# Weight load and hi/lo split of the DCN ranker: full-size landing buffers, in-place low halves, and separate activation and embedding buffers

A Trainium2 kernel in raw Bass, reviewed for correctness before it was run.

## The reference

~~~python
import numpy as np
import jax
import jax.numpy as jnp
def _softmax(x, axis=-1):
    return jax.nn.softmax(x, axis=axis)
def _gelu(x):
    return jax.nn.gelu(x, approximate=True)
def _silu(x):
    return jax.nn.silu(x)
def _sigmoid(x):
    return jax.nn.sigmoid(x)
def _layernorm(x, axis=-1, eps=1e-05):
    m = jnp.mean(x, axis=axis, keepdims=True)
    v = jnp.var(x, axis=axis, keepdims=True)
    return (x - m) / jnp.sqrt(v + eps)
def _scatter_add(tgt, idx, src, axis=0):
    return tgt.at[idx].add(src)
def _segment_sum(src, seg, n):
    return jax.ops.segment_sum(src, seg, n)
kernel_name = 'mk_rec_standalone_d1_rec_r8_72999e'
def setup_inputs(seed: int=0):
    np.random.seed(seed)
    _w = jnp.asarray
    def _rec_inputs():
        import jax
        import jax.numpy as jnp
        _rk = jax.random.key(seed)
        r_ids = jnp.stack([jax.random.randint(jax.random.fold_in(jax.random.fold_in(_rk, 1), 0), (2048,), 449, 999945, jnp.int32), jax.random.randint(jax.random.fold_in(jax.random.fold_in(_rk, 1), 1), (2048,), 18, 999839, jnp.int32), jax.random.randint(jax.random.fold_in(jax.random.fold_in(_rk, 1), 2), (2048,), 611, 999903, jnp.int32), jax.random.randint(jax.random.fold_in(jax.random.fold_in(_rk, 1), 3), (2048,), 200, 999716, jnp.int32), jax.random.randint(jax.random.fold_in(jax.random.fold_in(_rk, 1), 4), (2048,), 1, 999701, jnp.int32), jax.random.randint(jax.random.fold_in(jax.random.fold_in(_rk, 1), 5), (2048,), 64, 999919, jnp.int32), jax.random.randint(jax.random.fold_in(jax.random.fold_in(_rk, 1), 6), (2048,), 28, 999409, jnp.int32), jax.random.randint(jax.random.fold_in(jax.random.fold_in(_rk, 1), 7), (2048,), 49, 999881, jnp.int32), jax.random.randint(jax.random.fold_in(jax.random.fold_in(_rk, 1), 8), (2048,), 81, 999921, jnp.int32), jax.random.randint(jax.random.fold_in(jax.random.fold_in(_rk, 1), 9), (2048,), 341, 999959, jnp.int32), jax.random.randint(jax.random.fold_in(jax.random.fold_in(_rk, 1), 10), (2048,), 145, 999885, jnp.int32), jax.random.randint(jax.random.fold_in(jax.random.fold_in(_rk, 1), 11), (2048,), 1564, 999830, jnp.int32), jax.random.randint(jax.random.fold_in(jax.random.fold_in(_rk, 1), 12), (2048,), 427, 999549, jnp.int32), jax.random.randint(jax.random.fold_in(jax.random.fold_in(_rk, 1), 13), (2048,), 331, 999050, jnp.int32), jax.random.randint(jax.random.fold_in(jax.random.fold_in(_rk, 1), 14), (2048,), 3, 999906, jnp.int32), jax.random.randint(jax.random.fold_in(jax.random.fold_in(_rk, 1), 15), (2048,), 62, 999689, jnp.int32), jax.random.randint(jax.random.fold_in(jax.random.fold_in(_rk, 1), 16), (2048,), 30, 999653, jnp.int32), jax.random.randint(jax.random.fold_in(jax.random.fold_in(_rk, 1), 17), (2048,), 574, 999883, jnp.int32), jax.random.randint(jax.random.fold_in(jax.random.fold_in(_rk, 1), 18), (2048,), 275, 999449, jnp.int32), jax.random.randint(jax.random.fold_in(jax.random.fold_in(_rk, 1), 19), (2048,), 6, 999437, jnp.int32), jax.random.randint(jax.random.fold_in(jax.random.fold_in(_rk, 1), 20), (2048,), 171, 999767, jnp.int32), jax.random.randint(jax.random.fold_in(jax.random.fold_in(_rk, 1), 21), (2048,), 782, 999991, jnp.int32), jax.random.randint(jax.random.fold_in(jax.random.fold_in(_rk, 1), 22), (2048,), 11, 999726, jnp.int32), jax.random.randint(jax.random.fold_in(jax.random.fold_in(_rk, 1), 23), (2048,), 276, 999500, jnp.int32), jax.random.randint(jax.random.fold_in(jax.random.fold_in(_rk, 1), 24), (2048,), 29, 999909, jnp.int32), jax.random.randint(jax.random.fold_in(jax.random.fold_in(_rk, 1), 25), (2048,), 42, 124982, jnp.int32)], axis=1)
        return r_ids
    r_ids = _rec_inputs()
    def _L0_rec_setup():
        import jax, jax.numpy as jnp
        import numpy as np
        B, F, E, H = (512, 26, 64, 125000)
        D = F * E
        key = jax.random.key(seed)
        ks = jax.random.split(key, 12)
        s = 0.02
        return {'ids': jax.random.randint(ks[0], (B, F), 0, H), 'emb': jax.random.normal(ks[1], (H, E), jnp.float32) * s, 'cross_w': jax.random.normal(ks[2], (3, D), jnp.float32) * s, 'cross_b': jnp.zeros((3, D), jnp.float32), 'w1': jax.random.normal(ks[3], (D, 1024), jnp.float32) * s, 'b1': jnp.zeros((1024,), jnp.float32), 'w2': jax.random.normal(ks[4], (1024, 512), jnp.float32) * s, 'b2': jnp.zeros((512,), jnp.float32), 'w3': jax.random.normal(ks[5], (512, 256), jnp.float32) * s, 'b3': jnp.zeros((256,), jnp.float32), 'out_w': jax.random.normal(ks[6], (D + 256, 1), jnp.float32) * s, 'out_b': jnp.zeros((), jnp.float32)}
    _L0_rec_all = _L0_rec_setup()
    _L0_rec_in = {k: v for k, v in _L0_rec_all.items() if k in ('emb', 'cross_w', 'cross_b', 'w1', 'b1', 'w2', 'b2', 'w3', 'b3', 'out_w', 'out_b')}
    del _L0_rec_all
    return {'r_ids': r_ids, 'L0_rec_emb': _L0_rec_in['emb'], 'L0_rec_cross_w': _L0_rec_in['cross_w'], 'L0_rec_cross_b': _L0_rec_in['cross_b'], 'L0_rec_w1': _L0_rec_in['w1'], 'L0_rec_b1': _L0_rec_in['b1'], 'L0_rec_w2': _L0_rec_in['w2'], 'L0_rec_b2': _L0_rec_in['b2'], 'L0_rec_w3': _L0_rec_in['w3'], 'L0_rec_b3': _L0_rec_in['b3'], 'L0_rec_out_w': _L0_rec_in['out_w'], 'L0_rec_out_b': _L0_rec_in['out_b']}
def reference(r_ids, L0_rec_emb, L0_rec_cross_w, L0_rec_cross_b, L0_rec_w1, L0_rec_b1, L0_rec_w2, L0_rec_b2, L0_rec_w3, L0_rec_b3, L0_rec_out_w, L0_rec_out_b):
    import jax
    import jax.numpy as jnp
    def _L0_rec_ref(ids, emb, cross_w, cross_b, w1, b1, w2, b2, w3, b3, out_w, out_b):
        import jax, jax.numpy as jnp
        import numpy as np
        B, F, E, H = (512, 26, 64, 125000)
        D = F * E
        x0 = emb[ids].reshape(ids.shape[0], -1)
        x = x0
        for i in range(cross_w.shape[0]):
            s = x @ cross_w[i]
            x = x0 * s[:, None] + cross_b[i] + x
        h = jax.nn.relu(x0 @ w1 + b1)
        h = jax.nn.relu(h @ w2 + b2)
        h = jax.nn.relu(h @ w3 + b3)
        logit = jnp.concatenate([x, h], axis=1) @ out_w + out_b
        return jax.nn.sigmoid(logit)
    y = _L0_rec_ref(r_ids, L0_rec_emb, L0_rec_cross_w, L0_rec_cross_b, L0_rec_w1, L0_rec_b1, L0_rec_w2, L0_rec_b2, L0_rec_w3, L0_rec_b3, L0_rec_out_w, L0_rec_out_b)
    return y
_drawn_inputs = setup_inputs
def setup_inputs(seed=0):
    import zlib
    import numpy as np
    out = dict(_drawn_inputs(seed))
    spreads = {'L0_rec_cross_b': (0.0, 0.8),
     'L0_rec_b1': (0.0, 0.8),
     'L0_rec_b2': (0.0, 0.8),
     'L0_rec_b3': (0.0, 0.494)}
    factors = {'L0_rec_emb': 8.0,
     'L0_rec_cross_w': 8.0,
     'L0_rec_w1': 8.0,
     'L0_rec_w2': 8.0,
     'L0_rec_w3': 8.0}
    for name, (base, spread) in spreads.items():
        noise = np.random.default_rng([zlib.crc32(name.encode()), seed]).standard_normal(out[name].shape)
        drawn = base * np.exp(spread * noise) if base else spread * noise
        out[name] = jnp.asarray(drawn.astype(out[name].dtype))
    for name, factor in factors.items():
        out[name] = (out[name] * factor).astype(out[name].dtype)
    return out
~~~

## The kernel before

This version passed the check below.

~~~python
import concourse.bass as bass
from concourse import mybir
from contextlib import ExitStack
def dcn_ranker_kernel(nc, r_ids, emb, cross_w, cross_b, w1, b1, w2, b2, w3, b3, out_w, out_b, out):
    F32 = mybir.dt.float32
    F32R = mybir.dt.float32r
    I32 = mybir.dt.int32
    ALU = mybir.AluOpType
    ACT = mybir.ActivationFunctionType
    P = 128
    B, F = r_ids.shape
    H, E = emb.shape
    D = F * E
    N1, N2, N3 = w1.shape[1], w2.shape[1], w3.shape[1]
    CROSS = cross_w.shape[0]
    TILES = B // P
    K1, K2, K3 = D // P, N1 // P, N2 // P
    VECS = CROSS + 1
    W1C = N1 + VECS
    FPK = P // E
    SIZES = [4, 4, 3, 2]
    NG = len(SIZES)
    GROUPS = [list(range(sum(SIZES[:g]), sum(SIZES[:g + 1]))) for g in range(NG)]
    assert sum(SIZES) == K1
    LAST_SIZES = [4, 4, 2, 1, 1, 1]
    LAST_GROUPS = [list(range(sum(LAST_SIZES[:g]), sum(LAST_SIZES[:g + 1]))) for g in range(len(LAST_SIZES))]
    assert sum(LAST_SIZES) == K1
    def groups(t):
        return LAST_GROUPS if t == TILES - 1 else GROUPS
    FIRST = GROUPS[0][-1] * FPK + FPK
    FINAL = LAST_GROUPS[3][0] * FPK
    assert FIRST % 8 == 0
    def checked(t, f):
        if t == 0:
            return f >= FIRST
        return f % 8 == 1 or t == TILES - 1 and f >= FINAL
    def fields(ks):
        return range(ks[0] * FPK, (ks[-1] + 1) * FPK)
    cut = -(-W1C // 3)
    cut += cut % 2
    PIECES = [(0, cut), (cut, W1C - (W1C - cut) // 2), (W1C - (W1C - cut) // 2, W1C)]
    assert all((b - a) % 2 == 0 and 256 <= b - a <= 512 for a, b in PIECES)
    HB = N1 // P // 2
    assert N1 % P == 0 and N2 == 4 * P and N3 <= 512 and NG % 2 == 0 and HB * P <= 512
    STAGE = N1
    W2K, W3K = STAGE // N2, STAGE // N3
    LOADS = [("w1", k, 1) for k in range(K1)]
    LOADS += [("w2", k, W2K) for k in range(0, K2, W2K)]
    LOADS += [("w3", k, W3K) for k in range(0, K3, W3K)]
    SLOTS = 4
    FREED = [8, 9]
    SLOT = [n % SLOTS if n <= FREED[1] else 2 + n % 2 for n in range(len(LOADS))]
    BEFORE = [max((m for m in range(n) if SLOT[m] == SLOT[n]), default=None) for n in range(len(LOADS))]
    USE = [sum(SLOT[m] == SLOT[n] for m in range(n + 1)) for n in range(len(LOADS))]
    SPLITS = [range(0, 6), range(6, 10), range(10, 13), range(13, len(LOADS))]
    assert GROUPS[1][-1] * P + P == STAGE and FREED == [max(n for n in range(len(LOADS)) if SLOT[n] == i) for i in range(2)]
    assert all(GROUPS[g][-1] < SPLITS[g].stop for g in range(NG))
    ctx = ExitStack()
    with ctx:
        def sb(name, shape, dt=F32):
            return ctx.enter_context(nc.sbuf_tensor(name, shape, dt))
        def pb(name):
            return ctx.enter_context(nc.psum_tensor(name, [P, 512], F32))
        def sem(name):
            return ctx.enter_context(nc.semaphore(name))
        w1_hi, w1_lo = sb("w1_hi", [P, K1, W1C], F32R), sb("w1_lo", [P, K1, W1C], F32R)
        w2_hi, w2_lo = sb("w2_hi", [P, K2, N2], F32R), sb("w2_lo", [P, K2, N2], F32R)
        w3_hi, w3_lo = sb("w3_hi", [P, K3, N3], F32R), sb("w3_lo", [P, K3, N3], F32R)
        stage = sb("stage", [P, SLOTS, STAGE])
        h1, h2, h3 = stage[:, 2, :], stage[:, 3, 0:N2], stage[:, 3, N2:N2 + N3]
        b1_rows, b2_rows, b3_rows = sb("b1_rows", [P, N1]), sb("b2_rows", [P, N2]), sb("b3_rows", [P, N3])
        out_w_rows = sb("out_w_rows", [P, N3])
        out_b_rows = sb("out_b_rows", [P, 1])
        x_raw = sb("x_raw", [P, D])
        assert 2 * STAGE >= D
        x_buf = [x_raw[:, :], stage[:, 0:2, :].rearrange("p s c -> p (s c)")]
        xT_hi, xT_lo = sb("xT_hi", [P, K1, P], F32R), sb("xT_lo", [P, K1, P], F32R)
        h1T_hi, h1T_lo = sb("h1T_hi", [P, K2, P], F32R), sb("h1T_lo", [P, K2, P], F32R)
        h2T_hi, h2T_lo = sb("h2T_hi", [P, K3, P], F32R), sb("h2T_lo", [P, K3, P], F32R)
        end_row = sb("end_row", [P, E])
        ids = sb("ids", [P, TILES * F], I32)
        idx = sb("idx", [P, TILES * F], I32)
        assert 2 * TILES * F <= N1
        clamped, wrap = b1_rows[:, 0:TILES * F], b1_rows[:, TILES * F:2 * TILES * F]
        VR = (2 * CROSS + 1) * K1
        vec_rows = sb("vec_rows", [VR, P])
        vec_cols = sb("vec_cols", [P, VR])
        identity = sb("identity", [P, P])
        ones = sb("ones", [P, P])
        bias_sums = sb("bias_sums", [P, CROSS, K1])
        products = sb("products", [P, K1])
        sums, partials = sb("sums", [P, CROSS]), sb("partials", [P, CROSS])
        consts = sb("consts", [P, CROSS])
        dots = sb("dots", [P, TILES, VECS])
        h3_dots = sb("h3_dots", [P, TILES])
        scale = sb("scale", [P, TILES])
        term = sb("term", [P, TILES])
        logits = sb("logits", [P, TILES])
        result = sb("result", [P, TILES])
        table = sb("table", [P, 1])
        l1_bank = [pb(f"l1_bank{i}") for i in range(3)]
        l2_bank = pb("l2_bank")
        x_bank = [pb(f"x_bank{i}") for i in range(2)]
        h_bank = [pb(f"h_bank{i}") for i in range(2)]
        l3_bank = h_bank[1]
        H1_LAST = [h_bank[0], x_bank[0], h_bank[1], x_bank[1]]
        QB = K2 // len(H1_LAST)
        NH = N2 // 2
        L2_LAST, H2_LAST = [l2_bank, l1_bank[0]], [h_bank[0], x_bank[0]]
        HI_BANK = [l2_bank, h_bank[1], h_bank[0]]
        HALF = STAGE // 2
        def halves(n):
            return [(2 * n + i, slice(i * HALF, (i + 1) * HALF)) for i in range(2)]
        ids_loaded = sem("ids_loaded")
        end_row_loaded = sem("end_row_loaded")
        buf_filled = [sem(f"buf_filled{b}") for b in range(2)]
        vecs_loaded = sem("vecs_loaded")
        rows_loaded = sem("rows_loaded")
        stage_loaded = [sem(f"stage_loaded{i}") for i in range(SLOTS)]
        hi_staged = sem("hi_staged")
        hi_split = sem("hi_split")
        weights_split = sem("weights_split")
        identity_set = sem("identity_set")
        ones_set = sem("ones_set")
        vecs_transposed = sem("vecs_transposed")
        vec_cols_ready = sem("vec_cols_ready")
        cross_hi_ready = sem("cross_hi_ready")
        cross_ready = sem("cross_ready")
        partials_ready = sem("partials_ready")
        consts_summed = sem("consts_summed")
        consts_ready = sem("consts_ready")
        gathered = [[sem(f"gathered{b}_{g}") for g in range(NG)] for b in range(2)]
        gathered_last = [sem(f"gathered_last{g}") for g in range(len(LAST_GROUPS))]
        idx_ready = sem("idx_ready")
        x_transposed = sem("x_transposed")
        xT_hi_ready = sem("xT_hi_ready")
        xT_ready = sem("xT_ready")
        l1_done = sem("l1_done")
        h1_ready = sem("h1_ready")
        dots_ready = sem("dots_ready")
        h1_transposed = sem("h1_transposed")
        h1T_hi_ready = sem("h1T_hi_ready")
        h1T_ready = sem("h1T_ready")
        l2_done = sem("l2_done")
        h2_ready = sem("h2_ready")
        h2_transposed = sem("h2_transposed")
        h2T_hi_ready = sem("h2T_hi_ready")
        h2T_ready = sem("h2T_ready")
        l3_done = sem("l3_done")
        h3_ready = sem("h3_ready")
        h3_read = sem("h3_read")
        chained = sem("chained")
        logits_ready = sem("logits_ready")
        result_ready = sem("result_ready")
        stored = sem("stored")
        block = ctx.enter_context(nc.Block())
        @block.sync
        def _(sync):
            sync.dma_start(ids[:, :], r_ids.rearrange("(p t) f -> p (t f)", p=P)).then_inc(ids_loaded, 16)
            for n, (name, k, m) in enumerate(LOADS):
                if BEFORE[n] is not None:
                    sync.wait_ge(weights_split, 2 * (BEFORE[n] + 1))
                    sync.wait_ge(hi_split, BEFORE[n] + 1)
                src = {"w1": w1, "w2": w2, "w3": w3}[name][k * P:(k + m) * P, :]
                dst = stage[:, SLOT[n], :]
                if m > 1:
                    src = src.rearrange("(m p) c -> p m c", m=m)
                    dst = dst.rearrange("p (m c) -> p m c", m=m)
                sync.dma_start(dst, src).then_inc(stage_loaded[SLOT[n]], 16)
                if n == K1 - 1:
                    sync.wait_ge(idx_ready, 2)
                    for rows, vec in ((b1_rows, b1), (b2_rows, b2), (b3_rows, b3), (out_w_rows, out_w[D:D + N3, 0]), (out_b_rows, out_b)):
                        sync.dma_start(rows[:, :], vec.rearrange("(o n) -> o n", o=1).broadcast_to([P, rows.shape[1]])).then_inc(rows_loaded, 16)
            sync.wait_ge(result_ready, 1)
            sync.dma_start(out[:, 0].rearrange("(p t) -> p t", p=P), result[:, :]).then_inc(stored, 16)
            sync.wait_ge(stored, 16)
        @block.gpsimd
        def _(pool):
            pool.memset(identity[:, :], 0.0).then_inc(identity_set, 1)
            pool.wait_ge(identity_set, 1)
            pool.affine_select(out=identity[:, :], in_=identity[:, :], compare_op=ALU.not_equal, fill=1.0,
                               base=0, pattern=[[-1, P]], channel_multiplier=1).then_inc(identity_set, 1)
            pool.memset(ones[:, :], 1.0).then_inc(ones_set, 1)
            last_id = pool.to_reg(H - 1)
            for t in range(TILES):
                for g, ks in enumerate(groups(t)):
                    if t == 0:
                        pool.wait_ge(idx_ready, 1 if g == 0 else 2)
                    if t > 0 or g > 0:
                        pool.wait_ge(buf_filled[t % 2], NG * (t // 2) + g + t % 2)
                    landed = gathered_last[g] if t == TILES - 1 else gathered[t % 2][g]
                    for f in fields(ks):
                        dst = x_buf[t % 2][:, f * E:(f + 1) * E]
                        rows = bass.IndirectOffsetOnAxis(ap=idx[:, t * F + f:t * F + f + 1], axis=0)
                        if checked(t, f):
                            pool.indirect_dma_start(out=dst, out_offset=None, in_=emb, in_offset=rows,
                                                    bounds_check=last_id, oob_is_err=False).then_inc(landed, 16)
                        else:
                            pool.indirect_dma_start(out=dst, out_offset=None, in_=emb, in_offset=rows).then_inc(landed, 16)
        @block.scalar
        def _(act):
            act.dma_start(vec_rows[0:CROSS * K1, :], cross_w.rearrange("v (k p) -> (v k) p", p=P)).then_inc(vecs_loaded, 16)
            act.dma_start(vec_rows[CROSS * K1:VECS * K1, :],
                          out_w[0:D, 0].rearrange("(k p) -> k p", p=P)).then_inc(vecs_loaded, 16)
            act.dma_start(vec_rows[VECS * K1:VR, :], cross_b.rearrange("v (k p) -> (v k) p", p=P)).then_inc(vecs_loaded, 16)
            act.dma_start(end_row[:, :], emb[H - 1:H, :].broadcast_to([P, E])).then_inc(end_row_loaded, 16)
            act.wait_ge(ones_set, 1)
            act.activation(table[:, :], ones[:, 0:1], ACT.Sigmoid)
            def split_hi(n):
                name, k, m = LOADS[n]
                act.wait_ge(stage_loaded[SLOT[n]], 16 * USE[n])
                dst = {"w1": w1_hi, "w2": w2_hi, "w3": w3_hi}[name][:, k:k + m, 0:STAGE // m]
                src = stage[:, SLOT[n], :].rearrange("p (m c) -> p m c", m=m)
                act.activation(dst, src, ACT.Copy).then_inc(hi_split, 1)
                act.wait_ge(hi_split, n + 1)
                for i, cols in halves(n):
                    if i >= len(HI_BANK):
                        act.wait_ge(weights_split, i - len(HI_BANK) + 1)
                    bank = HI_BANK[i % len(HI_BANK)][:, 0:HALF]
                    if m == 1:
                        hi = dst[:, 0, cols]
                    else:
                        hi, bank = dst[:, (i % 2) * m // 2:(i % 2 + 1) * m // 2, :], bank.rearrange("p (m c) -> p m c", m=m // 2)
                    act.activation(bank, hi.bitcast(F32), ACT.Copy).then_inc(hi_staged, 1)
            def fill(t, g):
                fs = [f for f in fields(groups(t)[g]) if checked(t, f)]
                step = fs[1] - fs[0] if len(fs) > 1 else 1
                assert fs == list(range(fs[0], fs[-1] + 1, step))
                act.activation(x_buf[t % 2][:, 0:D].rearrange("p (f e) -> p f e", e=E)[:, fs[0]:fs[-1] + 1:step, :],
                               end_row[:, :].rearrange("p (o e) -> p o e", o=1).broadcast_to([P, len(fs), E]),
                               ACT.Copy).then_inc(buf_filled[t % 2], 1)
            def x_hi(t, g):
                act.wait_ge(x_transposed, NG * t + g + 1)
                ks = groups(t)[g]
                act.activation(xT_hi[:, ks[0]:ks[-1] + 1, :].rearrange("p k b -> p (k b)"),
                               x_bank[g % 2][:, 0:len(ks) * P], ACT.Copy).then_inc(xT_hi_ready, 1)
                if t + 2 < TILES:
                    for i, later in enumerate(groups(t + 2)):
                        if (ks[0] if g else 0) <= later[-1] <= ks[-1]:
                            fill(t + 2, i)
            def h1_hi(t):
                for half in range(2):
                    act.wait_ge(h1_transposed, 2 * t + half + 1)
                    act.activation(h1T_hi[:, half * HB:(half + 1) * HB, :].rearrange("p k b -> p (k b)"),
                                   h_bank[half][:, 0:HB * P], ACT.Relu).then_inc(h1T_hi_ready, 1)
            def h2_hi(t):
                act.wait_ge(h2_transposed, t + 1)
                act.activation(h2T_hi[:, :, :].rearrange("p k b -> p (k b)"), h_bank[0][:, 0:K3 * P],
                               ACT.Relu).then_inc(h2T_hi_ready, 1)
            def h2_hi_last(t):
                for half, bank in enumerate(H2_LAST):
                    act.wait_ge(h2_transposed, t + half + 1)
                    act.activation(h2T_hi[:, half * K3 // 2:(half + 1) * K3 // 2, :].rearrange("p k b -> p (k b)"),
                                   bank[:, 0:NH], ACT.Relu).then_inc(h2T_hi_ready, 1)
            def h1_hi_last(t):
                for q, bank in enumerate(H1_LAST):
                    act.wait_ge(h1_transposed, 2 * t + q + 1)
                    act.activation(h1T_hi[:, q * QB:(q + 1) * QB, :].rearrange("p k b -> p (k b)"),
                                   bank[:, 0:QB * P], ACT.Relu).then_inc(h1T_hi_ready, 1)
            def first_step():
                for g in range(NG):
                    for n in SPLITS[g]:
                        split_hi(n)
                        if n == FREED[1]:
                            act.wait_ge(weights_split, 2 * (FREED[0] + 1))
                            fill(1, 0)
                            fill(1, 1)
                            act.wait_ge(weights_split, 2 * (FREED[1] + 1))
                            fill(1, 2)
                            fill(1, 3)
                    x_hi(0, g)
                h1_hi(0)
            def step(t):
                x_hi(t, 0)
                h2_hi(t - 1)
                x_hi(t, 1)
                x_hi(t, 2)
                x_hi(t, 3)
                h1_hi(t)
            def last_step(t):
                x_hi(t, 0)
                h2_hi(t - 1)
                x_hi(t, 1)
                for g in range(2, len(LAST_GROUPS)):
                    x_hi(t, g)
                h1_hi_last(t)
                h2_hi_last(t)
            act.wait_ge(end_row_loaded, 16)
            for g in range(1, NG):
                fill(0, g)
            act.wait_ge(vecs_transposed, 1)
            act.activation(vec_cols[:, :], h_bank[0][:, 0:VR], ACT.Copy).then_inc(vec_cols_ready, 1)
            act.wait_ge(vec_cols_ready, 1)
            act.activation(w1_hi[:, :, N1:W1C], vec_cols[:, 0:VECS * K1].rearrange("p (v k) -> p k v", v=VECS),
                           ACT.Copy).then_inc(cross_hi_ready, 1)
            first_step()
            for t in range(1, TILES - 1):
                step(t)
            last_step(TILES - 1)
            act.wait_ge(logits_ready, 1)
            act.activation(result[:, :], logits[:, :], ACT.Sigmoid).then_inc(result_ready, 1)
        @block.vector
        def _(dve):
            links = [0]
            def link(instruction):
                links[0] += 1
                instruction.then_inc(chained, 1)
                dve.wait_ge(chained, links[0])
            def split_lo(n):
                name, k, m = LOADS[n]
                lo = {"w1": w1_lo, "w2": w2_lo, "w3": w3_lo}[name]
                for i, cols in halves(n):
                    dve.wait_ge(hi_staged, i + 1)
                    bank = HI_BANK[i % len(HI_BANK)][:, 0:HALF]
                    if m == 1:
                        dst, src = lo[:, k, cols], stage[:, SLOT[n], cols]
                    else:
                        first = k + (i % 2) * m // 2
                        dst, width = lo[:, first:first + m // 2, 0:STAGE // m], STAGE // m
                        src = stage[:, SLOT[n], cols].rearrange("p (m c) -> p m c", c=width)
                        bank = bank.rearrange("p (m c) -> p m c", c=width)
                    dve.tensor_tensor(dst, src, bank, ALU.subtract).then_inc(weights_split, 1)
            def x_lo(t, g):
                dve.wait_ge(xT_hi_ready, NG * t + g + 1)
                ks = groups(t)[g]
                dve.tensor_tensor(xT_lo[:, ks[0]:ks[-1] + 1, :].rearrange("p k b -> p (k b)"), x_bank[g % 2][:, 0:len(ks) * P],
                                  xT_hi[:, ks[0]:ks[-1] + 1, :].rearrange("p k b -> p (k b)").bitcast(F32),
                                  ALU.subtract).then_inc(xT_ready, 1)
            def relu_lo(bank, cols, hi, lo, done):
                dve.scalar_tensor_tensor(out=lo, in0=bank[:, 0:cols], scalar=0.0, in1=hi.bitcast(F32),
                                         op0=ALU.max, op1=ALU.subtract).then_inc(done, 1)
            def l1_out(t):
                for i, ((a, b), bank) in enumerate(zip(PIECES, l1_bank)):
                    e = min(b, N1)
                    dve.wait_ge(l1_done, len(PIECES) * t + i + 1)
                    dve.tensor_tensor(h1[:, a:e], bank[:, 0:e - a], b1_rows[:, a:e], ALU.add).then_inc(h1_ready, 1)
            def dots_out(t):
                a = PIECES[-1][0]
                dve.tensor_copy(dots[:, t, :],
                                l1_bank[-1][:, N1 - a:W1C - a]).then_inc(dots_ready, 1)
            def l2_out(t):
                dve.wait_ge(l2_done, t + 1)
                dve.tensor_tensor(h2[:, :], l2_bank[:, 0:N2], b2_rows[:, :], ALU.add).then_inc(h2_ready, 1)
            def l2_out_last(t):
                for half, bank in enumerate(L2_LAST):
                    dve.wait_ge(l2_done, t + half + 1)
                    part = slice(half * NH, (half + 1) * NH)
                    dve.tensor_tensor(h2[:, part], bank[:, 0:NH], b2_rows[:, part], ALU.add).then_inc(h2_ready, 1)
            def h2_lo_last(t):
                for half, bank in enumerate(H2_LAST):
                    dve.wait_ge(h2T_hi_ready, t + half + 1)
                    part = slice(half * K3 // 2, (half + 1) * K3 // 2)
                    relu_lo(bank, NH, h2T_hi[:, part, :].rearrange("p k b -> p (k b)"),
                            h2T_lo[:, part, :].rearrange("p k b -> p (k b)"), h2T_ready)
            def l3_out(t):
                dve.wait_ge(l3_done, t + 1)
                dve.tensor_tensor(h3[:, :], l3_bank[:, 0:N3], b3_rows[:, :], ALU.add).then_inc(h3_ready, 1)
                dve.wait_ge(h3_ready, t + 1)
                dve.scalar_tensor_tensor(out=h3[:, :], in0=h3[:, :], scalar=0.0, in1=out_w_rows[:, :], op0=ALU.max,
                                         op1=ALU.mult, accum_out=h3_dots[:, t:t + 1]).then_inc(h3_read, 1)
            def h1_lo(t):
                for half in range(2):
                    dve.wait_ge(h1T_hi_ready, 2 * t + half + 1)
                    part = slice(half * HB, (half + 1) * HB)
                    relu_lo(h_bank[half], HB * P, h1T_hi[:, part, :].rearrange("p k b -> p (k b)"),
                            h1T_lo[:, part, :].rearrange("p k b -> p (k b)"), h1T_ready)
            def h1_lo_last(t):
                for q, bank in enumerate(H1_LAST):
                    dve.wait_ge(h1T_hi_ready, 2 * t + q + 1)
                    part = slice(q * QB, (q + 1) * QB)
                    relu_lo(bank, QB * P, h1T_hi[:, part, :].rearrange("p k b -> p (k b)"),
                            h1T_lo[:, part, :].rearrange("p k b -> p (k b)"), h1T_ready)
            def h2_lo(t):
                dve.wait_ge(h2T_hi_ready, t + 1)
                relu_lo(h_bank[0], K3 * P, h2T_hi[:, :, :].rearrange("p k b -> p (k b)"),
                        h2T_lo[:, :, :].rearrange("p k b -> p (k b)"), h2T_ready)
            def cross_consts():
                b = vec_cols[:, VECS * K1:VR].rearrange("p (v k) -> p v k", v=CROSS)
                link(dve.tensor_copy(bias_sums[:, 0, :], b[:, 0, :]))
                for i in range(1, CROSS):
                    link(dve.tensor_tensor(bias_sums[:, i, :], bias_sums[:, i - 1, :], b[:, i, :], ALU.add))
                for i in range(CROSS):
                    link(dve.tensor_tensor_reduce(out=products[:, :], in0=bias_sums[:, i, :],
                                                  in1=vec_cols[:, (i + 1) * K1:(i + 2) * K1], scale=1.0, scalar=0.0,
                                                  op0=ALU.mult, op1=ALU.add, accum_out=sums[:, i:i + 1]))
                dve.tensor_copy(partials[:, :], sums[:, :]).then_inc(partials_ready, 1)
            def cross_logits():
                dve.wait_ge(consts_ready, 1)
                dve.wait_ge(dots_ready, TILES)
                link(dve.tensor_scalar(scale[:, :], dots[:, :, 0], 1.0, None, ALU.add))
                for i in range(1, CROSS):
                    link(dve.tensor_tensor(term[:, :], scale[:, :], dots[:, :, i], ALU.mult))
                    link(dve.scalar_tensor_tensor(out=scale[:, :], in0=term[:, :], scalar=consts[:, i - 1:i],
                                                  in1=scale[:, :], op0=ALU.add, op1=ALU.add))
                link(dve.tensor_tensor(scale[:, :], scale[:, :], dots[:, :, CROSS], ALU.mult))
                link(dve.tensor_scalar(term[:, :], scale[:, :], consts[:, CROSS - 1:CROSS], out_b_rows[:, 0:1], ALU.add, ALU.add))
            def first_step():
                for g in range(NG):
                    for n in SPLITS[g]:
                        split_lo(n)
                    if g == 0:
                        cross_consts()
                    x_lo(0, g)
                dve.wait_ge(consts_summed, 1)
                dve.tensor_copy(consts[:, :], h_bank[1][:, 0:CROSS]).then_inc(consts_ready, 1)
                dve.wait_ge(rows_loaded, 5 * 16)
                dve.wait_ge(weights_split, 2 * len(LOADS))
                dve.wait_ge(hi_split, len(LOADS))
                l1_out(0)
                dots_out(0)
                h1_lo(0)
            def begin(t):
                x_lo(t, 0)
                l2_out(t - 1)
                h2_lo(t - 1)
                l3_out(t - 1)
                x_lo(t, 1)
                x_lo(t, 2)
            def step(t):
                begin(t)
                x_lo(t, 3)
                l1_out(t)
                dots_out(t)
                h1_lo(t)
            def last_step(t):
                begin(t)
                for g in range(3, len(LAST_GROUPS)):
                    x_lo(t, g)
                l1_out(t)
                h1_lo_last(t)
                dots_out(t)
                cross_logits()
                l2_out_last(t)
                h2_lo_last(t)
                l3_out(t)
            def to_indices(a, b):
                c, w = clamped[:, a:b], wrap[:, a:b]
                link(dve.tensor_scalar(c, ids[:, a:b], float(-H), float(H - 1), ALU.max, ALU.min))
                if b > FIRST:
                    last = (TILES - 1) * F + FINAL - a
                    link(dve.tensor_scalar(c[:, 0:F - a], ids[:, a:F], float(-H), float(H), ALU.max, ALU.min))
                    every, given = (x.rearrange("p (t f) -> p t f", f=F)[:, :, 1::8] for x in (clamped, ids[:, :]))
                    link(dve.tensor_scalar(every, given, float(-H), float(H), ALU.max, ALU.min))
                    link(dve.tensor_scalar(c[:, last:], ids[:, a + last:b], float(-H), float(H), ALU.max, ALU.min))
                link(dve.tensor_scalar(w, c, 0.0, float(H), ALU.is_lt, ALU.mult))
                link(dve.tensor_tensor(idx[:, a:b], c, w, ALU.add))
                dve.sem_inc(idx_ready, 1)
            dve.wait_ge(ids_loaded, 16)
            to_indices(0, FIRST)
            to_indices(FIRST, TILES * F)
            dve.wait_ge(cross_hi_ready, 1)
            dve.tensor_tensor(w1_lo[:, :, N1:W1C], vec_cols[:, 0:VECS * K1].rearrange("p (v k) -> p k v", v=VECS),
                              w1_hi[:, :, N1:W1C].bitcast(F32), ALU.subtract).then_inc(cross_ready, 1)
            first_step()
            for t in range(1, TILES - 1):
                step(t)
            last_step(TILES - 1)
            dve.wait_ge(h3_read, TILES)
            dve.tensor_tensor(logits[:, :], term[:, :], h3_dots[:, :], ALU.add).then_inc(logits_ready, 1)
        @block.tensor
        def _(pe):
            def three_passes(bank_of, hi, lo, w_hi, w_lo, k, last_k):
                for n, (x, w) in enumerate(((hi, w_hi), (hi, w_lo), (lo, w_hi))):
                    for bank, a, b in bank_of:
                        done = pe.matmul(bank[:, 0:b - a], x[:, k, :], w[:, k, a:b],
                                         start=(k == 0 and n == 0), stop=(k == last_k and n == 2))
                return done
            def transpose_x(t, g):
                if NG * t + g >= 2:
                    pe.wait_ge(xT_ready, NG * t + g - 1)
                ks = groups(t)[g]
                if t == TILES - 1:
                    pe.wait_ge(gathered_last[g], 16 * len(ks) * FPK)
                else:
                    pe.wait_ge(gathered[t % 2][g], 16 * len(ks) * FPK * (t // 2 + 1))
                for i, k in enumerate(ks):
                    done = pe.transpose(x_bank[g % 2][:, i * P:(i + 1) * P], x_buf[t % 2][:, k * P:(k + 1) * P], identity[:, :])
                done.then_inc(x_transposed, 1)
            def l1(t, g, part=slice(None), first=False):
                ks = groups(t)[g][part]
                if ks[0] == 0 and t > 0:
                    pe.wait_ge(dots_ready, t)
                pe.wait_ge(xT_ready, NG * t + g + 1)
                for k in ks:
                    if first:
                        pe.wait_ge(weights_split, 2 * (k + 1))
                        pe.wait_ge(hi_split, k + 1)
                    if k < K1 - 1:
                        three_passes([(l1_bank[i], a, b) for i, (a, b) in enumerate(PIECES)],
                                     xT_hi, xT_lo, w1_hi, w1_lo, k, K1 - 1)
                    else:
                        for i, (a, b) in enumerate(PIECES):
                            three_passes([(l1_bank[i], a, b)], xT_hi, xT_lo, w1_hi, w1_lo, k, K1 - 1).then_inc(l1_done, 1)
            def h1_chunks(t, bank, ks):
                for i, k in enumerate(ks):
                    piece = next(n for n, (a, b) in enumerate(PIECES) if (k + 1) * P <= b)
                    pe.wait_ge(h1_ready, len(PIECES) * t + piece + 1)
                    done = pe.transpose(bank[:, i * P:(i + 1) * P], h1[:, k * P:(k + 1) * P], identity[:, :])
                done.then_inc(h1_transposed, 1)
            def transpose_h1(t):
                for half in range(2):
                    if half == 1 and t > 0:
                        pe.wait_ge(h3_ready, t)
                    h1_chunks(t, h_bank[half], range(half * HB, (half + 1) * HB))
            def transpose_h1_last(t):
                pe.wait_ge(h3_ready, t)
                for q, bank in enumerate(H1_LAST):
                    h1_chunks(t, bank, range(q * QB, (q + 1) * QB))
            def l2(t, ks):
                pe.wait_ge(h1T_ready, 2 * t + 1 + ks[-1] // HB)
                for k in ks:
                    done = three_passes([(l2_bank, 0, N2)], h1T_hi, h1T_lo, w2_hi, w2_lo, k, K2 - 1)
                if ks[-1] == K2 - 1:
                    done.then_inc(l2_done, 1)
            def l2_last(t):
                for q in range(len(H1_LAST)):
                    pe.wait_ge(h1T_ready, 2 * t + 1 + q)
                    ks = range(q * QB, (q + 1) * QB)
                    order = [(k, half) for k in ks for half in range(2)] if ks[-1] < K2 - 1 else \
                        [(k, half) for half in range(2) for k in ks]
                    for k, half in order:
                        for n, (x, w) in enumerate(((h1T_hi, w2_hi), (h1T_hi, w2_lo), (h1T_lo, w2_hi))):
                            done = pe.matmul(L2_LAST[half][:, 0:NH], x[:, k, :], w[:, k, half * NH:(half + 1) * NH],
                                             start=(k == 0 and n == 0), stop=(k == K2 - 1 and n == 2))
                        if k == K2 - 1:
                            done.then_inc(l2_done, 1)
            def transpose_h2(t):
                pe.wait_ge(h2_ready, t + 1)
                for i in range(K3):
                    done = pe.transpose(h_bank[0][:, i * P:(i + 1) * P], h2[:, i * P:(i + 1) * P], identity[:, :])
                done.then_inc(h2_transposed, 1)
            def transpose_h2_last(t):
                for half, bank in enumerate(H2_LAST):
                    pe.wait_ge(h2_ready, t + half + 1)
                    for i in range(K3 // 2):
                        k = half * K3 // 2 + i
                        done = pe.transpose(bank[:, i * P:(i + 1) * P], h2[:, k * P:(k + 1) * P], identity[:, :])
                    done.then_inc(h2_transposed, 1)
            def l3(t, halves=1):
                for half in range(halves):
                    pe.wait_ge(h2T_ready, t + half + 1)
                    for k in range(half * K3 // halves, (half + 1) * K3 // halves):
                        done = three_passes([(l3_bank, 0, N3)], h2T_hi, h2T_lo, w3_hi, w3_lo, k, K3 - 1)
                done.then_inc(l3_done, 1)
            BODY, LAST = slice(0, -1), slice(-1, None)
            def first_step():
                transpose_x(0, 0)
                for g in range(NG):
                    l1(0, g, BODY, first=True)
                    if g < NG - 1:
                        transpose_x(0, g + 1)
                    l1(0, g, LAST, first=True)
                pe.wait_ge(ones_set, 1)
                pe.wait_ge(partials_ready, 1)
                pe.wait_ge(weights_split, 2 * len(LOADS))
                pe.matmul(h_bank[1][:, 0:CROSS], ones[:, :], partials[:, :], start=True, stop=True).then_inc(consts_summed, 1)
                pe.wait_ge(consts_ready, 1)
                transpose_h1(0)
                pe.wait_ge(hi_split, len(LOADS))
                l2(0, range(0, HB))
            def begin(t):
                transpose_x(t, 0)
                l2(t - 1, range(HB, K2))
                l1(t, 0, slice(0, 1))
                transpose_h2(t - 1)
                l1(t, 0, slice(1, -1))
                l3(t - 1)
                transpose_x(t, 1)
                l1(t, 0, LAST)
                l1(t, 1, BODY)
                transpose_x(t, 2)
                l1(t, 1, LAST)
            def step(t):
                begin(t)
                l1(t, 2, BODY)
                transpose_x(t, 3)
                l1(t, 2, LAST)
                l1(t, 3)
                transpose_h1(t)
                l2(t, range(0, HB))
            def last_step(t):
                begin(t)
                for g in range(3, len(LAST_GROUPS)):
                    transpose_x(t, g)
                    l1(t, g - 1)
                l1(t, len(LAST_GROUPS) - 1)
                transpose_h1_last(t)
                l2_last(t)
                transpose_h2_last(t)
                l3(t, halves=2)
            pe.wait_ge(identity_set, 2)
            pe.wait_ge(vecs_loaded, 3 * 16)
            pe.transpose(h_bank[0][:, 0:VR], vec_rows[:, :], identity[0:VR, 0:VR]).then_inc(vecs_transposed, 1)
            pe.wait_ge(cross_ready, 1)
            first_step()
            for t in range(1, TILES - 1):
                step(t)
            last_step(TILES - 1)
_INS = ["r_ids", "L0_rec_emb", "L0_rec_cross_w", "L0_rec_cross_b", "L0_rec_w1", "L0_rec_b1", "L0_rec_w2", "L0_rec_b2",
        "L0_rec_w3", "L0_rec_b3", "L0_rec_out_w", "L0_rec_out_b"]
def kernel(**inputs):
    import numpy as _np
    import concourse.bacc as _bacc
    from concourse import mybir as _mybir
    from concourse.bass_utils import run_bass_kernel_spmd as _run
    nc = _bacc.Bacc("TRN2", target_bir_lowering=False, num_devices=1)
    arrays, args = {}, []
    for name in _INS:
        a = _np.ascontiguousarray(inputs[name])
        if a.ndim == 0:
            a = a.reshape(1)
        arrays[f"in_{name}"] = a
        args.append(nc.dram_tensor(f"in_{name}", a.shape, _mybir.dt.from_np(a.dtype), kind="ExternalInput").ap())
    rows = inputs["r_ids"].shape[0]
    args.append(nc.dram_tensor("out_0", (rows, 1), _mybir.dt.float32, kind="ExternalOutput").ap())
    dcn_ranker_kernel(nc, *args)
    r = _run(nc, [arrays], core_ids=[0])
    return r.results[0]["out_0"]
~~~

## The change

The four-slot staging ring for the weights is removed. Each weight block is loaded straight into a full-size raw buffer that shares its bytes with the low half, so `lo = raw - hi` is formed in place. All loads can then be issued up front with one semaphore each, the PSUM round trip of the high half goes away, and `h1`, `h2`, `h3` and the second embedding buffer get memory of their own. The last three weight blocks are split after the first tile's layer 1, and the PE waits for the blocks it needs only when it first uses them.

~~~diff
--- before.py
+++ after.py
@@ -41,20 +41,15 @@
     PIECES = [(0, cut), (cut, W1C - (W1C - cut) // 2), (W1C - (W1C - cut) // 2, W1C)]
     assert all((b - a) % 2 == 0 and 256 <= b - a <= 512 for a, b in PIECES)
     HB = N1 // P // 2
     assert N1 % P == 0 and N2 == 4 * P and N3 <= 512 and NG % 2 == 0 and HB * P <= 512
-    STAGE = N1
-    W2K, W3K = STAGE // N2, STAGE // N3
+    WIDTH = N1
+    W2K, W3K = WIDTH // N2, WIDTH // N3
     LOADS = [("w1", k, 1) for k in range(K1)]
     LOADS += [("w2", k, W2K) for k in range(0, K2, W2K)]
     LOADS += [("w3", k, W3K) for k in range(0, K3, W3K)]
-    SLOTS = 4
-    FREED = [8, 9]
-    SLOT = [n % SLOTS if n <= FREED[1] else 2 + n % 2 for n in range(len(LOADS))]
-    BEFORE = [max((m for m in range(n) if SLOT[m] == SLOT[n]), default=None) for n in range(len(LOADS))]
-    USE = [sum(SLOT[m] == SLOT[n] for m in range(n + 1)) for n in range(len(LOADS))]
-    SPLITS = [range(0, 6), range(6, 10), range(10, 13), range(13, len(LOADS))]
-    assert GROUPS[1][-1] * P + P == STAGE and FREED == [max(n for n in range(len(LOADS)) if SLOT[n] == i) for i in range(2)]
+    SPLITS = [range(0, 6), range(6, 10), range(10, 13), range(13, 15)]
+    LATE = range(15, len(LOADS))
     assert all(GROUPS[g][-1] < SPLITS[g].stop for g in range(NG))
     ctx = ExitStack()
     with ctx:
         def sb(name, shape, dt=F32):
@@ -62,19 +57,18 @@
         def pb(name):
             return ctx.enter_context(nc.psum_tensor(name, [P, 512], F32))
         def sem(name):
             return ctx.enter_context(nc.semaphore(name))
-        w1_hi, w1_lo = sb("w1_hi", [P, K1, W1C], F32R), sb("w1_lo", [P, K1, W1C], F32R)
-        w2_hi, w2_lo = sb("w2_hi", [P, K2, N2], F32R), sb("w2_lo", [P, K2, N2], F32R)
-        w3_hi, w3_lo = sb("w3_hi", [P, K3, N3], F32R), sb("w3_lo", [P, K3, N3], F32R)
-        stage = sb("stage", [P, SLOTS, STAGE])
-        h1, h2, h3 = stage[:, 2, :], stage[:, 3, 0:N2], stage[:, 3, N2:N2 + N3]
+        with nc.sbuf_tensor("w1_raw", [P, K1, W1C], F32) as w1_raw, nc.sbuf_tensor("w2_raw", [P, K2, N2], F32) as w2_raw, \
+                nc.sbuf_tensor("w3_raw", [P, K3, N3], F32) as w3_raw:
+            pass
+        w1_lo, w2_lo, w3_lo = sb("w1_lo", [P, K1, W1C], F32R), sb("w2_lo", [P, K2, N2], F32R), sb("w3_lo", [P, K3, N3], F32R)
+        w1_hi, w2_hi, w3_hi = sb("w1_hi", [P, K1, W1C], F32R), sb("w2_hi", [P, K2, N2], F32R), sb("w3_hi", [P, K3, N3], F32R)
+        h1, h2, h3 = sb("h1", [P, N1]), sb("h2", [P, N2]), sb("h3", [P, N3])
         b1_rows, b2_rows, b3_rows = sb("b1_rows", [P, N1]), sb("b2_rows", [P, N2]), sb("b3_rows", [P, N3])
         out_w_rows = sb("out_w_rows", [P, N3])
         out_b_rows = sb("out_b_rows", [P, 1])
-        x_raw = sb("x_raw", [P, D])
-        assert 2 * STAGE >= D
-        x_buf = [x_raw[:, :], stage[:, 0:2, :].rearrange("p s c -> p (s c)")]
+        x_buf = [sb(f"x_raw{b}", [P, D]) for b in range(2)]
         xT_hi, xT_lo = sb("xT_hi", [P, K1, P], F32R), sb("xT_lo", [P, K1, P], F32R)
         h1T_hi, h1T_lo = sb("h1T_hi", [P, K2, P], F32R), sb("h1T_lo", [P, K2, P], F32R)
         h2T_hi, h2T_lo = sb("h2T_hi", [P, K3, P], F32R), sb("h2T_lo", [P, K3, P], F32R)
         end_row = sb("end_row", [P, E])
@@ -106,19 +100,18 @@
         H1_LAST = [h_bank[0], x_bank[0], h_bank[1], x_bank[1]]
         QB = K2 // len(H1_LAST)
         NH = N2 // 2
         L2_LAST, H2_LAST = [l2_bank, l1_bank[0]], [h_bank[0], x_bank[0]]
-        HI_BANK = [l2_bank, h_bank[1], h_bank[0]]
-        HALF = STAGE // 2
-        def halves(n):
-            return [(2 * n + i, slice(i * HALF, (i + 1) * HALF)) for i in range(2)]
+        def parts(n):
+            name, k, m = LOADS[n]
+            of = {"w1": (w1_raw, w1_hi, w1_lo), "w2": (w2_raw, w2_hi, w2_lo), "w3": (w3_raw, w3_hi, w3_lo)}[name]
+            return [w[:, k:k + m, 0:WIDTH // m] for w in of]
         ids_loaded = sem("ids_loaded")
         end_row_loaded = sem("end_row_loaded")
         buf_filled = [sem(f"buf_filled{b}") for b in range(2)]
         vecs_loaded = sem("vecs_loaded")
         rows_loaded = sem("rows_loaded")
-        stage_loaded = [sem(f"stage_loaded{i}") for i in range(SLOTS)]
-        hi_staged = sem("hi_staged")
+        weights_loaded = [sem(f"weights_loaded{n}") for n in range(len(LOADS))]
         hi_split = sem("hi_split")
         weights_split = sem("weights_split")
         identity_set = sem("identity_set")
         ones_set = sem("ones_set")
@@ -157,17 +150,10 @@
         @block.sync
         def _(sync):
             sync.dma_start(ids[:, :], r_ids.rearrange("(p t) f -> p (t f)", p=P)).then_inc(ids_loaded, 16)
             for n, (name, k, m) in enumerate(LOADS):
-                if BEFORE[n] is not None:
-                    sync.wait_ge(weights_split, 2 * (BEFORE[n] + 1))
-                    sync.wait_ge(hi_split, BEFORE[n] + 1)
-                src = {"w1": w1, "w2": w2, "w3": w3}[name][k * P:(k + m) * P, :]
-                dst = stage[:, SLOT[n], :]
-                if m > 1:
-                    src = src.rearrange("(m p) c -> p m c", m=m)
-                    dst = dst.rearrange("p (m c) -> p m c", m=m)
-                sync.dma_start(dst, src).then_inc(stage_loaded[SLOT[n]], 16)
+                src = {"w1": w1, "w2": w2, "w3": w3}[name][k * P:(k + m) * P, :].rearrange("(m p) c -> p m c", m=m)
+                sync.dma_start(parts(n)[0], src).then_inc(weights_loaded[n], 16)
                 if n == K1 - 1:
                     sync.wait_ge(idx_ready, 2)
                     for rows, vec in ((b1_rows, b1), (b2_rows, b2), (b3_rows, b3), (out_w_rows, out_w[D:D + N3, 0]), (out_b_rows, out_b)):
                         sync.dma_start(rows[:, :], vec.rearrange("(o n) -> o n", o=1).broadcast_to([P, rows.shape[1]])).then_inc(rows_loaded, 16)
@@ -206,28 +192,16 @@
             act.dma_start(end_row[:, :], emb[H - 1:H, :].broadcast_to([P, E])).then_inc(end_row_loaded, 16)
             act.wait_ge(ones_set, 1)
             act.activation(table[:, :], ones[:, 0:1], ACT.Sigmoid)
             def split_hi(n):
-                name, k, m = LOADS[n]
-                act.wait_ge(stage_loaded[SLOT[n]], 16 * USE[n])
-                dst = {"w1": w1_hi, "w2": w2_hi, "w3": w3_hi}[name][:, k:k + m, 0:STAGE // m]
-                src = stage[:, SLOT[n], :].rearrange("p (m c) -> p m c", m=m)
-                act.activation(dst, src, ACT.Copy).then_inc(hi_split, 1)
-                act.wait_ge(hi_split, n + 1)
-                for i, cols in halves(n):
-                    if i >= len(HI_BANK):
-                        act.wait_ge(weights_split, i - len(HI_BANK) + 1)
-                    bank = HI_BANK[i % len(HI_BANK)][:, 0:HALF]
-                    if m == 1:
-                        hi = dst[:, 0, cols]
-                    else:
-                        hi, bank = dst[:, (i % 2) * m // 2:(i % 2 + 1) * m // 2, :], bank.rearrange("p (m c) -> p m c", m=m // 2)
-                    act.activation(bank, hi.bitcast(F32), ACT.Copy).then_inc(hi_staged, 1)
+                raw, hi, _ = parts(n)
+                act.wait_ge(weights_loaded[n], 16)
+                act.activation(hi, raw, ACT.Copy).then_inc(hi_split, 1)
             def fill(t, g):
                 fs = [f for f in fields(groups(t)[g]) if checked(t, f)]
                 step = fs[1] - fs[0] if len(fs) > 1 else 1
                 assert fs == list(range(fs[0], fs[-1] + 1, step))
-                act.activation(x_buf[t % 2][:, 0:D].rearrange("p (f e) -> p f e", e=E)[:, fs[0]:fs[-1] + 1:step, :],
+                act.activation(x_buf[t % 2][:, :].rearrange("p (f e) -> p f e", e=E)[:, fs[0]:fs[-1] + 1:step, :],
                                end_row[:, :].rearrange("p (o e) -> p o e", o=1).broadcast_to([P, len(fs), E]),
                                ACT.Copy).then_inc(buf_filled[t % 2], 1)
             def x_hi(t, g):
                 act.wait_ge(x_transposed, NG * t + g + 1)
@@ -260,17 +234,16 @@
             def first_step():
                 for g in range(NG):
                     for n in SPLITS[g]:
                         split_hi(n)
-                        if n == FREED[1]:
-                            act.wait_ge(weights_split, 2 * (FREED[0] + 1))
-                            fill(1, 0)
-                            fill(1, 1)
-                            act.wait_ge(weights_split, 2 * (FREED[1] + 1))
-                            fill(1, 2)
-                            fill(1, 3)
+                        if n == 0:
+                            cross_hi()
+                        if n == 1:
+                            fills()
                     x_hi(0, g)
                 h1_hi(0)
+                for n in LATE:
+                    split_hi(n)
             def step(t):
                 x_hi(t, 0)
                 h2_hi(t - 1)
                 x_hi(t, 1)
@@ -284,16 +257,20 @@
                 for g in range(2, len(LAST_GROUPS)):
                     x_hi(t, g)
                 h1_hi_last(t)
                 h2_hi_last(t)
-            act.wait_ge(end_row_loaded, 16)
-            for g in range(1, NG):
-                fill(0, g)
-            act.wait_ge(vecs_transposed, 1)
-            act.activation(vec_cols[:, :], h_bank[0][:, 0:VR], ACT.Copy).then_inc(vec_cols_ready, 1)
-            act.wait_ge(vec_cols_ready, 1)
-            act.activation(w1_hi[:, :, N1:W1C], vec_cols[:, 0:VECS * K1].rearrange("p (v k) -> p k v", v=VECS),
-                           ACT.Copy).then_inc(cross_hi_ready, 1)
+            def cross_hi():
+                act.wait_ge(vecs_transposed, 1)
+                act.activation(vec_cols[:, :], h_bank[0][:, 0:VR], ACT.Copy).then_inc(vec_cols_ready, 1)
+                act.wait_ge(vec_cols_ready, 1)
+                act.activation(w1_hi[:, :, N1:W1C], vec_cols[:, 0:VECS * K1].rearrange("p (v k) -> p k v", v=VECS),
+                               ACT.Copy).then_inc(cross_hi_ready, 1)
+            def fills():
+                act.wait_ge(end_row_loaded, 16)
+                for t in range(2):
+                    for g in range(NG):
+                        if t > 0 or g > 0:
+                            fill(t, g)
             first_step()
             for t in range(1, TILES - 1):
                 step(t)
             last_step(TILES - 1)
@@ -306,21 +283,11 @@
                 links[0] += 1
                 instruction.then_inc(chained, 1)
                 dve.wait_ge(chained, links[0])
             def split_lo(n):
-                name, k, m = LOADS[n]
-                lo = {"w1": w1_lo, "w2": w2_lo, "w3": w3_lo}[name]
-                for i, cols in halves(n):
-                    dve.wait_ge(hi_staged, i + 1)
-                    bank = HI_BANK[i % len(HI_BANK)][:, 0:HALF]
-                    if m == 1:
-                        dst, src = lo[:, k, cols], stage[:, SLOT[n], cols]
-                    else:
-                        first = k + (i % 2) * m // 2
-                        dst, width = lo[:, first:first + m // 2, 0:STAGE // m], STAGE // m
-                        src = stage[:, SLOT[n], cols].rearrange("p (m c) -> p m c", c=width)
-                        bank = bank.rearrange("p (m c) -> p m c", c=width)
-                    dve.tensor_tensor(dst, src, bank, ALU.subtract).then_inc(weights_split, 1)
+                raw, hi, lo = parts(n)
+                dve.wait_ge(hi_split, n + 1)
+                dve.tensor_tensor(lo, raw, hi.bitcast(F32), ALU.subtract).then_inc(weights_split, 1)
             def x_lo(t, g):
                 dve.wait_ge(xT_hi_ready, NG * t + g + 1)
                 ks = groups(t)[g]
                 dve.tensor_tensor(xT_lo[:, ks[0]:ks[-1] + 1, :].rearrange("p k b -> p (k b)"), x_bank[g % 2][:, 0:len(ks) * P],
@@ -403,13 +370,13 @@
                     x_lo(0, g)
                 dve.wait_ge(consts_summed, 1)
                 dve.tensor_copy(consts[:, :], h_bank[1][:, 0:CROSS]).then_inc(consts_ready, 1)
                 dve.wait_ge(rows_loaded, 5 * 16)
-                dve.wait_ge(weights_split, 2 * len(LOADS))
-                dve.wait_ge(hi_split, len(LOADS))
                 l1_out(0)
                 dots_out(0)
                 h1_lo(0)
+                for n in LATE:
+                    split_lo(n)
             def begin(t):
                 x_lo(t, 0)
                 l2_out(t - 1)
                 h2_lo(t - 1)
@@ -482,10 +449,9 @@
                     pe.wait_ge(dots_ready, t)
                 pe.wait_ge(xT_ready, NG * t + g + 1)
                 for k in ks:
                     if first:
-                        pe.wait_ge(weights_split, 2 * (k + 1))
-                        pe.wait_ge(hi_split, k + 1)
+                        pe.wait_ge(weights_split, k + 1)
                     if k < K1 - 1:
                         three_passes([(l1_bank[i], a, b) for i, (a, b) in enumerate(PIECES)],
                                      xT_hi, xT_lo, w1_hi, w1_lo, k, K1 - 1)
                     else:
@@ -507,8 +473,11 @@
                 for q, bank in enumerate(H1_LAST):
                     h1_chunks(t, bank, range(q * QB, (q + 1) * QB))
             def l2(t, ks):
                 pe.wait_ge(h1T_ready, 2 * t + 1 + ks[-1] // HB)
+                if t == 0:
+                    last = LOADS.index(("w2", ks[-1] // W2K * W2K, W2K))
+                    pe.wait_ge(weights_split, last + 1)
                 for k in ks:
                     done = three_passes([(l2_bank, 0, N2)], h1T_hi, h1T_lo, w2_hi, w2_lo, k, K2 - 1)
                 if ks[-1] == K2 - 1:
                     done.then_inc(l2_done, 1)
@@ -536,8 +505,10 @@
                         k = half * K3 // 2 + i
                         done = pe.transpose(bank[:, i * P:(i + 1) * P], h2[:, k * P:(k + 1) * P], identity[:, :])
                     done.then_inc(h2_transposed, 1)
             def l3(t, halves=1):
+                if t == 0:
+                    pe.wait_ge(weights_split, len(LOADS))
                 for half in range(halves):
                     pe.wait_ge(h2T_ready, t + half + 1)
                     for k in range(half * K3 // halves, (half + 1) * K3 // halves):
                         done = three_passes([(l3_bank, 0, N3)], h2T_hi, h2T_lo, w3_hi, w3_lo, k, K3 - 1)
@@ -551,13 +522,11 @@
                         transpose_x(0, g + 1)
                     l1(0, g, LAST, first=True)
                 pe.wait_ge(ones_set, 1)
                 pe.wait_ge(partials_ready, 1)
-                pe.wait_ge(weights_split, 2 * len(LOADS))
                 pe.matmul(h_bank[1][:, 0:CROSS], ones[:, :], partials[:, :], start=True, stop=True).then_inc(consts_summed, 1)
                 pe.wait_ge(consts_ready, 1)
                 transpose_h1(0)
-                pe.wait_ge(hi_split, len(LOADS))
                 l2(0, range(0, HB))
             def begin(t):
                 transpose_x(t, 0)
                 l2(t - 1, range(HB, K2))
~~~

## The check

The check is the build for the chip, then a run in the instruction-level simulator with its race detector on. The run must end, and the outputs must be finite and agree with the reference within bounds. The ways it can end:

A. it passes
B. a data race: two accesses to the same memory (SBUF, PSUM or DRAM) that nothing orders, a PSUM bank conflict among them
C. a semaphore race: a wait that different increments can meet, or an increment or clear that is not ordered with a wait and can change what the wait sees
D. deadlock or hang: instructions wait on each other for ever, whether the build finds the cycle, the simulator stops, or the run times out
E. NaN or inf turns up in an output or on the way
F. wrong values: finite, but they differ from the reference by more than the check allows
G. a read of memory that was never written or still holds another tile's data, or an access out of bounds
H. the build refuses the kernel: no space, an operand or instruction that the hardware rules do not allow, or a check of the builder such as low-precision accumulation
I. the chip stops the program with an error

## The review, before the run

**Aliased raw and lo buffers (riskiest).** The `with nc.sbuf_tensor("w1_raw", ...)` block ends with `pass`, so the three raw tensors are freed at once. `w1_lo, w2_lo, w3_lo` are allocated next, in the same order and with the same byte sizes (53456, 16384, 4096), so they should land on the same addresses. The accesses to the shared bytes are chained:
- The DMA writes raw and increments `weights_loaded[n]`.
- ACT waits for 16, reads raw, writes hi and increments `hi_split`.
- DVE waits for `hi_split` at `n + 1`, reads raw and hi, and writes lo over exactly the bytes of raw.
- PE waits on `weights_split`.

PE no longer waits on `hi_split`, but DVE's wait carries that order. `xT_hi` already reaches PE this way, through `xT_ready` alone. Every read uses the name that last wrote the bytes, so the values hold even if the simulator keeps the tensors apart.

**Columns 1024:1028.** The early DVE write of `w1_lo[:, :, N1:W1C]` runs beside DMAs into `w1_raw[:, k, 0:1024]`. The bytes are disjoint, though the strided span interleaves with the loads. The passing version already had ACT writing `w1_hi[:, 1, 0:1024]` unordered with DVE's strided read of `w1_hi[:, :, N1:W1C]`, so a bounding-range false alarm is unlikely.

**Space.** The old layout took about 211,000 bytes per partition. The new one drops 23,040 (stage and `x_raw`) and adds 20,480 (h1, h2, h3 and two x buffers), giving about 208,450. About 212,990 is usable. It fits only because raw is freed; keeping raw would add 73,936. Semaphores number about 70 of the 256 on the core, of which some are reserved.

**Counts.** `LOADS` has 13 + 4 + 1 = 18 entries. `SPLITS` covers 0–14 and `LATE` covers 15–17. ACT and DVE follow the same order, so `hi_split` and `weights_split` both end at 18.
- Layer 1 waits for `k + 1`.
- `l2(0, 0..3)` finds index 14 and waits for 15.
- `l2(0, 4..7)` finds index 16 and waits for 17.
- `l3(0)` waits for 18.

Later tiles follow these waits on the same engine.

**Deadlock.** `cross_hi()` follows `split_hi(0)` and needs the PE transpose of `vec_rows`, which waits for the three DMAs into `vec_rows` and for Pool's `identity`. `fills()` needs `end_row_loaded`. Pool's later tile-0 gathers wait for `buf_filled[0]` at 1, 2, 3, which `fills()` supplies; `buf_filled[1]` reaches 4 as tile 1 needs. The late splits follow `h1_hi(0)` and `h1_lo(0)`. PE needs 15 splits before that point and asks for 17 only in `begin(1)`. Among the loads Sync waits only for `idx_ready`, which depends on no weight. No cycle is found.

**Removed waits.** `h1`, `h2`, `h3` and `x_buf[1]` no longer overlap the stage, so `l1_out(0)` and `fill(1, g)` write fresh memory. Refills from tile 2 on still follow `x_transposed`.

**PSUM.** The staging use of `l2_bank`, `h_bank[0]` and `h_bank[1]` is gone. ACT's read of `h_bank[0]` for `vec_cols` precedes `cross_hi_ready`, then `cross_ready`, which PE awaits. `h_bank[1]` holds the constants until `consts_ready`. The x, h and l1 bank handshakes are unchanged.

**Shapes and dtypes.** `parts(n)` gives `[128, 1, 1024]`, `[128, 2, 512]` and `[128, 4, 256]`, matching the `"(m p) c -> p m c"` source. The loads are plain F32, so no DMA cast is needed. hi and lo are still written as F32R by ACT and DVE. DVE has two SBUF inputs, both starting at partition 0. `x_buf` and `h1` are now handles, and every use slices them.

**Numerics.** Rounding to hi and then subtracting gives the same split as before.

**Least trust.** The freed raw handles used after their context closes: a lifetime check, or an F32R producer check by address, could object.

A 87%, B 4%, C 1%, D 1%, E 1%, F 1%, G 2%, H 3%, I 0%.

Forecast: A.

## The result

The version passed the check. It also gave the right result on a Trainium2 chip.

## Which parts matter

Each of these was run through the same check:

- the change without its part at lines 407 to 487 (from `dve.wait_ge(weights_split, 2 * len(LOADS))`) of the kernel before: deadlocked ("DeadlockException: Deadlock detected! / simulate(): machine quiescent with 22 timeline(s) still parked — deadlock: /   core 0 I-1294: parked on SemWait { wait: SyncWait { sync_type: semaphore, id: 150, ant_name: Some("x_transposed"), wait_mode: sem_ge_imm, wait_value: Some(3), wait_reg: None }, receive_overhead_ns: 8 }")

## Why

**Landing buffers and low halves.** The freed `w1_raw`, `w2_raw`, `w3_raw` and the later `w1_lo`, `w2_lo`, `w3_lo` match in size and order, so each low half should take its raw block's bytes. By the review's count the kernel needs about 208,450 bytes per partition, and unshared raw buffers would add 73,936. Since the build succeeded, the space was reused; the exact pairing of names is read from the code.

The chain is DMA, then ACT after `act.wait_ge(weights_loaded[n], 16)`, then DVE after `dve.wait_ge(hi_split, n + 1)`, then PE after `weights_split`. DVE cannot overwrite raw before ACT has read it, because `hi_split` is raised by the ACT instruction that reads raw. Waiting for `n` instead would drop that order (not run). Declaring the hi tensors before the lo ones would put hi over raw and reduce the low half to nothing (not run).

In `dve.tensor_tensor(lo, raw, hi.bitcast(F32), ALU.subtract)` the output covers its first input element for element. The Trainium skill, page "VectorE: DVE Perf Modes", gives `tensor_tensor` no two-port mode, so the split-half hazard it describes for single-source operations does not arise.

**Counts of the first tile.** Each block used to raise `weights_split` twice; now it raises it once. The waits had to be halved with it. The run with the part at lines 407 to 487 left out tests this. In that run PE keeps `pe.wait_ge(weights_split, 2 * (k + 1))`, while `split_lo` already counts singly.

In PE code order, `l1(0, 1, BODY)` with k = 4, 5, 6 comes before `transpose_x(0, 2)`, and k = 6 asks for 14. In DVE code order, the splits of `SPLITS[0]` to `SPLITS[2]` raise the count to 13, and `x_lo(0, 2)` comes before the next split. In ACT code order, `x_hi(0, 2)` comes after its own 13 splits and waits for `x_transposed` at 3.

So PE waits for a 14th split from DVE. DVE waits in `x_lo(0, 2)` for `xT_hi_ready` from ACT. ACT waits for the transpose that stands behind PE's wait. The reported park on `x_transposed` with value 3 agrees with this.

With `k + 1` the ring stays open. Before `transpose_x(0, 1)` PE needs 3 of 10 reachable splits; before `transpose_x(0, 2)`, 7 of 13; before `transpose_x(0, 3)`, 10 of 15; for the rest of layer 1, 13 of 15.

The old DVE wait for `2 * len(LOADS)`, which is 36, could not have been met either, since all 18 blocks would raise the count only to 18, and without the late low splits, as in that run, it could reach 15 at most. The run stopped before showing that.

**Late blocks.** Blocks 15 to 17 are split after `h1_hi(0)` on ACT and `h1_lo(0)` on DVE. PE's `l2(0, range(0, HB))` finds index 14 and waits for 15, already done by then. The second half waits for 17 in `begin(1)`, and `l3(0)` for 18. Without the new wait in `l2`, PE could read w2 before it was split (not run).

**Removed guards.** `h1`, `h2`, `h3` and `x_buf[1]` now own their memory, so the DVE wait for all splits before `l1_out(0)` and ACT's waits before `fill(1, g)` protect nothing. The high half no longer passes through `l2_bank` and `h_bank`, so those bank handshakes are also unneeded.

**Not settled.** The left-out part joins the DVE waits, the late low splits and PE's layer-1 wait. The run does not separate them; naming PE's k = 6 rests on the count above.

## On a chip

A simulator pass does not settle what a chip does; the result states that a Trainium2 run also came out right, though it does not cover every timing. The code gives each weight load its own semaphore and waits for 16, which is what the Trainium skill, page "DMA: Bandwidth & Descriptors", asks for in-flight transfers.

## The review in hindsight

The forecast of A was right. What decided it was closing the shared raw and lo bytes with the chain from `weights_loaded[n]` through `hi_split` to `weights_split`, and the count of late blocks: "PE needs 15 splits before that point and asks for 17 only in `begin(1)`".

There is one real gap. The review states "Layer 1 waits for `k + 1`" and later "No cycle is found", but its deadlock paragraph never checks the ring of PE, ACT and DVE between the x groups of tile 0. That ring is where the run with a part left out jammed. The check needed `SPLITS`, the `BODY` slices and the places of `x_hi` and `x_lo` in the code order: 7 splits asked before `transpose_x(0, 2)`, against 13 reachable. The conclusion was correct, but this step was not shown.

## What to carry to other kernels

When a change alters how often a semaphore is raised per block, recompute every wait on it on every engine; the run that kept waits in the old unit deadlocked, and by the count above one such threshold is enough to close the ring. For each wait in a pipeline of several engines, count the increments the producer can reach before it blocks on something placed behind that wait. When a landing buffer shares bytes with a result, check that each writer is ordered after every reader of the old contents.
